# A change to a kernel

A Trainium2 kernel in raw Bass. Each change is traced through the code before it is run; then its result is given, and at the end why.

## The inputs

The reference program's inputs, by name, type and shape:

~~~text
x: float32 [100000, 16]
src: int32 [150000]
dst: int32 [150000]
L0_gnn_W1: float32 [64, 32]
L0_gnn_b1: float32 [64]
L0_gnn_W2: float32 [16, 64]
L0_gnn_b2: float32 [16]
L1_gnn_W_enc0: float32 [16, 128]
L1_gnn_b_enc0: float32 [128]
L1_gnn_W_enc1: float32 [128, 128]
L1_gnn_b_enc1: float32 [128]
L1_gnn_W_conv: float32 [128, 128]
L1_gnn_b_conv: float32 [128]
L1_gnn_ln_g: float32 [128]
L1_gnn_ln_b: float32 [128]
L1_gnn_W_dec0: float32 [128, 128]
L1_gnn_b_dec0: float32 [128]
L1_gnn_W_dec1: float32 [128, 16]
L1_gnn_b_dec1: float32 [16]
~~~

## The kernel

This version passes the check below. Parts that the changes do not touch are left out, as marked.

~~~python
import concourse.bass as bass
from concourse import mybir
from contextlib import ExitStack
F32 = mybir.dt.float32
F16 = mybir.dt.float16
I32 = mybir.dt.int32
ALU = mybir.AluOpType
ACT = mybir.ActivationFunctionType
AX = mybir.AxisListType.X
P = 128
D0 = 16
HID = 64
# ... lines 13 to 16 left out
ET = 8
LN_EPS = 1e-5
FAR = 1 << 20
class Steps:
    def __init__(self, eng, sem):
        self.eng, self.sem, self.base, self.n, self.per = eng, sem, 0, 0, 0
    def begin(self, k):
        if isinstance(k, int) and k == 0:
# ... lines 25 to 33 left out
class Block:
    def __init__(self, i, h, lag):
        back = -((h - lag) // 2)
        self.h = (h - lag) % 2
        self.turn = i - back if isinstance(i, int) else (i + (-back) if back else i)
        self.k = 2 * i + (h - lag)
    def after(self, n):
        return not isinstance(self.k, int) or self.k >= n
def staged(eng, stages, n):
    def at(i, h, wanted):
        for lag, work in stages:
            if wanted(lag):
                work(Block(i, h, lag))
    most = max(lag for lag, _ in stages)
    first = -(-(most + 2) // 2)
    for i in range(min(first, n)):
        for h in range(2):
            at(i, h, lambda lag: 2 * i + h >= lag)
    if n > first:
        with eng.Fori(first, n) as i:
            for h in range(2):
                at(i, h, lambda lag: True)
    for i in range(n, n + (most + 1) // 2):
        for h in range(2):
            at(i, h, lambda lag: 2 * n <= 2 * i + h < 2 * n + lag)
def spread(ap, n):
    return ap.unsqueeze(len(ap.shape)).to_broadcast([*ap.shape, n])
def along(ap, n):
    return ap.unsqueeze(1).to_broadcast([ap.shape[0], n, ap.shape[1]])
def turns(eng, body, n):
    body(0)
    if n > 1:
        with eng.Fori(1, n) as i:
            body(i)
def live_turns(eng, body, more_sb, n):
    more = eng.value_load(more_sb[0:1, 0:1], min_val=0, max_val=n - 1)
    body(0)
    if n > 1:
        with eng.Fori(1, n) as i:
            with eng.If(i <= more):
                body(i)
            eng.nop()
    return more
def wait_apart(eng, sem, value, passed):
    eng.wait_ge(sem, value)
    eng.sem_inc(passed, 1)
def cleared_after(nc, ctx, prefix=""):
    made = []
    def clear():
        nc.clear_and_free_semaphores(made)
        nc.all_engine_barrier()
    ctx.callback(clear)
    def sem(name):
        made.append(nc.alloc_semaphore(prefix + name))
        return made[-1]
    return sem
class Shapes:
    def __init__(self, N, E):
        self.N, self.E = N, E
        unit = 2 * WIDE
        self.S = -(-N // (P * unit)) * unit
        self.NP = P * self.S
        self.PAD = self.NP - 1
        self.TRASH = self.NP
        self.L = -(-E // (P * ET)) * ET
        self.PAIRS = -(-E // (2 * ET * P))
        self.CAP = (self.PAIRS + 1) * 2 * ET * P
        assert N < self.NP and self.S % (2 * SLOTS) == 0 and self.S // 2 <= 512
        assert self.NP + 2 * P < FAR and self.CAP < FAR
def phase_edges(nc, K, z, src, dst, T, x):
    S, L, half = z.S, z.L, z.S // 2
    with ExitStack() as ctx:
        sb = lambda n, s, d: ctx.enter_context(nc.sbuf_tensor(n, s, d))
        sem = lambda n: ctx.enter_context(nc.semaphore(n))
        ends = sb("a_ends", [P, 2, L], I32)
        endf = sb("a_endf", [P, 2, L], F32)
        quo = sb("a_quo", [P, 2, L], F32)
        quo_i = sb("a_quo_i", [P, 2, L], I32)
        tmp = sb("a_tmp", [P, 2, L], F32)
        keys = sb("a_keys", [P, L, 5], F32)
        item = sb("a_item", [P, L, 3], I32)
        kept = sb("a_kept", [P, L], F32)
        rank = sb("a_rank", [P, L], F32)
        onesL = sb("a_onesL", [P, L], F32)
        base = sb("a_base", [P, 4], F32)
        count_f = sb("a_count_f", [P, 2], F32)
        count_i = sb("a_count_i", [P, 2], I32)
        fill = sb("a_fill", [P, 2 * z.CAP // P], I32)
        keyb = [sb(f"a_keyb{h}", [P, ET, 5], F32) for h in range(2)]
# ... lines 123 to 128 stand in the diff
        zero = sb("a_zero", [P, S * D0 // 4], F32)
        zero16 = sb("a_zero16", [P, P], F16)
        ps = [ctx.enter_context(nc.psum_tensor(f"a_ps{j}", [P, 512], F32)) for j in range(6)]
        psb = ctx.enter_context(nc.psum_tensor("a_psb", [P, 4], F32))
        ends_ready = sem("a_ends_ready"); ends_padded = sem("a_ends_padded"); zero_ready = sem("a_zero_ready")
        step = sem("a_step"); totals = sem("a_totals"); bases = sem("a_bases")
        fill_ready = sem("a_fill_ready"); filled = sem("a_filled")
# ... lines 136 to 142 stand in the diff
        block = ctx.enter_context(nc.Block())
        NB = L // ET
        TURN = NB // 2
        full = z.E // L
        rest = z.E - full * L
        nfull = z.N // S
        nrest = z.N - nfull * S
        @block.sync
        def _(sp):
            sp.wait_ge(ends_padded, 1)
            for a, v in enumerate((src, dst)):
                sp.dma_start(ends[0:full, a, :], v[0:full * L].rearrange("(p c) -> p c", c=L)).then_inc(ends_ready, 16)
                sp.dma_start(ends[full:full + 1, a, 0:rest], v[full * L:z.E].rearrange("(p c) -> p c", p=1)).then_inc(ends_ready, 16)
            sp.wait_ge(fill_ready, 1)
            sp.dma_start(T["edges"].rearrange("(p c) w -> p (c w)", p=P), fill[:, :]).then_inc(filled, 16)
            sp.wait_ge(zero_ready, 1)
            for name in ("acc_s", "acc_d"):
                for q in range(4):
                    w = S * D0 // 4
                    sp.dma_start(T[name][0:z.NP, :].rearrange("(p s) f -> p (s f)", s=S)[:, q * w:(q + 1) * w], zero[:, :]).then_inc(zeroed, 16)
                sp.dma_start(T[name][z.NP:z.NP + 2 * P, :].rearrange("(p a) f -> p (a f)", a=2), zero[:, 0:2 * D0]).then_inc(zeroed, 16)
            sp.dma_start(T["acc"][z.NP:z.NP + 2 * P, :].rearrange("(p a) f -> p (a f)", a=2), zero[:, 0:2 * D]).then_inc(zeroed, 16)
            sp.dma_start(T["x"][0:z.N, :], x[:, :]).then_inc(zeroed, 16)
            left = z.NP - z.N
            sp.dma_start(T["x"][z.N:z.NP, :].rearrange("(p c) f -> p (c f)", c=D0), zero[0:left // D0, 0:D0 * D0]).then_inc(zeroed, 16)
            sp.wait_ge(items_ready, 1)
            def body(i):
                for h in range(2):
                    if not isinstance(i, int):
                        sp.wait_ge(self_ready, i * (2 * ET) + (h - 1) * ET)
                    c = (2 * i + h) * ET
                    sp.dma_start(keyb[h][:, :, :], keys[:, bass.ds(c, ET), :]).then_inc(keyb_ready[h], 16)
                    if not isinstance(i, int):
                        sp.wait_ge(packed[h], i * (16 * ET))
                    sp.dma_start(itemb[h][:, :, :], item[:, bass.ds(c, ET), :]).then_inc(itemb_ready[h], 16)
            turns(sp, body, TURN)
            if NB % 2:
                sp.wait_ge(self_ready, (NB - 2) * ET)
                sp.dma_start(keyb[0][:, :, :], keys[:, L - ET:L, :]).then_inc(keyb_ready[0], 16)
                sp.wait_ge(packed[0], TURN * 16 * ET)
                sp.dma_start(itemb[0][:, :, :], item[:, L - ET:L, :]).then_inc(itemb_ready[0], 16)
            sp.wait_ge(attr_ready, 1)
            sp.dma_start(T["attr"].rearrange("(p s) f -> p s f", s=S), attr[:, :, :]).then_inc(stored, 16)
            sp.wait_ge(stored, 16)
            sp.wait_ge(filled, 16)
            sp.wait_ge(zeroed, 16 * 13)
        @block.gpsimd
        def _(pool):
            pool.memset(ends[:, :, :], z.PAD).then_inc(ends_padded, 1)
            pool.memset(fill[:, :], z.PAD).then_inc(fill_ready, 1)
            def scatter(h, n):
                pool.wait_ge(filled, 16)
                wait_apart(pool, itemb_ready[h], n, K["passed"])
                for j in range(ET):
                    pool.indirect_dma_start(
                        T["edges"][:, :], bass.IndirectOffsetOnAxis(ap=itemb[h][:, j, 0:1], axis=0),
                        itemb[h][:, j, 1:3], None, bounds_check=z.CAP - 1, oob_is_err=False,
                    ).then_inc(packed[h], 16)
            def body(i):
                for h in range(2):
                    scatter(h, 16 * (i + 1))
            turns(pool, body, TURN)
            if NB % 2:
                scatter(0, 16 * (TURN + 1))
            pool.wait_ge(packed[0], 16 * ET * ((NB + 1) // 2))
# ... lines 208 to 224 stand in the diff
        @block.vector
        def _(dve):
            v = nc.vector
            st = Steps(dve, step)
            v.memset(zero[:, :], 0.0).then_inc(zero_ready, 1)
            v.memset(onesL[:, :], 1.0)
            st.link(v.memset(zero16[:, :], 0.0))
            dve.wait_ge(ends_ready, 64)
            v.tensor_copy(item[:, :, 1:3].rearrange("p c a -> p a c"), ends[:, :, :])
            st.link(v.tensor_copy(endf[:, :, :], ends[:, :, :]))
            st.link(v.tensor_scalar(quo[:, :, :], endf[:, :, :], 1.0 / S, None, ALU.mult))
            st.link(v.tensor_copy(quo_i[:, :, :], quo[:, :, :]))
            st.link(v.tensor_copy(quo[:, :, :], quo_i[:, :, :]))
            st.link(v.scalar_tensor_tensor(tmp[:, :, :], quo[:, :, :], -float(S), endf[:, :, :], ALU.mult, ALU.add))
            st.link(v.tensor_scalar(tmp[:, :, :], tmp[:, :, :], 0.0, None, ALU.is_lt))
            st.link(v.tensor_tensor(quo[:, :, :], quo[:, :, :], tmp[:, :, :], ALU.subtract))
            st.link(v.scalar_tensor_tensor(tmp[:, :, :], quo[:, :, :], -float(S), endf[:, :, :], ALU.mult, ALU.add))
            st.link(v.tensor_scalar(tmp[:, :, :], tmp[:, :, :], float(S), None, ALU.is_ge))
# ... lines 243 to 249 stand in the diff
            st.link(v.tensor_copy(count_f[:, 0:1], rank[:, L - 1:L]))
            v.tensor_copy(count_f[:, 1:2], rank[:, L - 1:L]).then_inc(totals, 1)
            dve.wait_ge(bases, 1)
            st.link(v.tensor_copy(base[:, 0:2], psb[:, 0:2]))
            st.link(v.tensor_scalar(rank[:, :], rank[:, :], base[:, 0:1], -1.0, ALU.add, ALU.add))
            st.link(v.scalar_tensor_tensor(rank[:, :], keys[:, :, 4], float(FAR), rank[:, :], ALU.mult, ALU.add))
            st.link(v.tensor_copy(item[:, :, 0], rank[:, :]))
            both = 2 * ET * P
            st.link(v.tensor_scalar(base[:, 2:3], base[:, 1:2], -1.0, 0.0, ALU.add, ALU.max))
            st.link(v.tensor_copy(count_i[:, 0:1], base[:, 2:3]))
            st.link(v.tensor_scalar(K["more"][:, :], count_i[:, 0:1], both.bit_length() - 1, None, ALU.logical_shift_right))
            v.tensor_copy(count_i[:, 1:2], K["more"][:, :]).then_inc(items_ready, 1)
            def hot(h, n, first):
                dve.wait_ge(keyb_ready[h], n)
                for j in range(ET):
                    q = j % 2
                    if not (first and h == 0 and j < 2):
# ... lines 267 to 273 stand in the diff
                for h in range(2):
                    hot(h, 16 * (i + 1), isinstance(i, int))
            turns(dve, body, TURN)
            if NB % 2:
                hot.base = TURN * 2 * ET
                hot(0, 16 * (TURN + 1), False)
            dve.wait_ge(hist_done, 1)
            for k in range(3):
                for q in range(2):
                    last = v.tensor_copy(hist[:, k, q * half:(q + 1) * half], ps[2 * k + q][:, 0:half])
            st.link(last)
            st.link(v.tensor_tensor(root[:, 0, :], hist[:, 0, :], hist[:, 1, :], ALU.add))
            v.tensor_scalar(root[:, 0, :], root[:, 0, :], 1e-5, None, ALU.max)
            v.tensor_scalar(root[:, 1, :], hist[:, 1, :], 1.0, None, ALU.add).then_inc(deg_ready, 1)
            dve.wait_ge(roots, 1)
            st.link(v.reciprocal(root[:, :, :], root[:, :, :]))
            v.tensor_copy(attr[:, :, 0:2].rearrange("p s a -> p a s"), root[:, :, :])
            v.tensor_scalar(hist[:, 0, :], hist[:, 2, :], 2.0, None, ALU.mult)
            st.link(v.tensor_scalar(hist[:, 1, :], hist[:, 2, :], 1.0, None, ALU.add))
            st.link(v.tensor_tensor(hist[:, 0:2, :], hist[:, 0:2, :], root[:, :, :], ALU.mult))
            v.tensor_tensor(attr[:, :, 2:4].rearrange("p s a -> p a s"), hist[:, 0:2, :], root[:, :, :], ALU.mult).then_inc(attr_ready, 1)
        @block.tensor
        def _(pe):
            t = nc.tensor
            pe.wait_ge(totals, 1)
            t.matmul(psb[:, 0:1], K["before"][:, :], count_f[:, 0:1], start=True, stop=True)
            t.matmul(psb[:, 1:2], K["ones"][:, :], count_f[:, 1:2], start=True, stop=True).then_inc(bases, 1)
            for j in range(6):
                t.matmul(ps[j][:, 0:half], zero16[:, :], K["iota"][:, 0:half], start=True, stop=False)
            def add(n, j):
                q = j % 2
                pe.wait_ge(hot_ready, n)
                for k, (part, slot) in enumerate(((0, 0), (1, 1), (2, 1))):
                    if k == 2:
                        pe.wait_ge(self_ready, n)
                    for w in range(2):
                        last = t.matmul(ps[2 * k + w][:, 0:half], hot_part[q][:, part, :],
                                        hot_slot[q][:, slot, w * half:(w + 1) * half], start=False, stop=False)
                last.then_inc(hot_used, 1)
            def body(i):
                for j in range(2 * ET):
                    add(i * (2 * ET) + j + 1, j)
            turns(pe, body, TURN)
            if NB % 2:
                for j in range(ET):
                    add(TURN * 2 * ET + j + 1, j)
            for j in range(6):
                last = t.matmul(ps[j][:, 0:half], zero16[:, :], K["iota"][:, 0:half], start=False, stop=True)
            last.then_inc(hist_done, 1)
def phase_constants(nc, K, z, w):
    with ExitStack() as ctx:
        sb = lambda n, s, d: ctx.enter_context(nc.sbuf_tensor(n, s, d))
        sem = cleared_after(nc, ctx)
        wide = sb("c_wide", [P, max(z.S, P)], I32)
        diff = sb("c_diff", [P, P], I32)
        chan = sb("c_chan", [P, ET], I32)
        patterns = sem("c_patterns"); cleared = sem("c_cleared"); loaded = sem("c_loaded")
        made = sem("c_made")
        block = ctx.enter_context(nc.Block())
        @block.gpsimd
        def _(pool):
            pool.iota(wide[:, :], [[1, max(z.S, P)]], base=0, channel_multiplier=0)
            pool.iota(diff[:, :], [[1, P]], base=0, channel_multiplier=-1)
            pool.iota(chan[:, :], [[0, ET // 2], [P, 2]], base=z.TRASH, channel_multiplier=1).then_inc(patterns, 1)
        @block.vector
        def _(dve):
            v = nc.vector
            for name in ("w_ref", "w_ref_out", "w_self_a", "w_self_b", "w_enc0"):
                last = v.memset(K[name][...], 0.0)
            last.then_inc(cleared, 1)
            v.memset(K["ones"][:, :], 1.0)
            v.memset(K["eps"][:, :], LN_EPS)
            dve.wait_ge(patterns, 1)
            v.tensor_copy(K["iota"][:, :], wide[:, :])
            v.tensor_copy(K["trash"][:, :], chan[:, :])
            v.tensor_scalar(K["ident"][:, :], diff[:, :], 0.0, None, ALU.is_equal)
            v.tensor_scalar(K["earlier"][:, :], diff[:, :], 0.0, None, ALU.is_lt)
            v.tensor_scalar(K["before"][:, :], diff[:, :], 0.0, None, ALU.is_gt).then_inc(made, 1)
        @block.sync
        def _(sp):
            n = 0
            def load(out, in_):
                sp.dma_start(out, in_, allow_slow_non_contiguous=True).then_inc(loaded, 16)
            sp.wait_ge(cleared, 1)
            own = w["L0_gnn_W1"][:, 0:D0].rearrange("m k -> k m")
            other = w["L0_gnn_W1"][:, D0:2 * D0].rearrange("m k -> k m")
            W2T = w["L0_gnn_W2"].rearrange("o h -> h o")
            load(K["w_ref"][0:D0, 0:HID], own)
            load(K["w_ref"][0:D0, HID:P], other)
            load(K["w_ref"][TW:TW + D0, 0:HID], other)
            load(K["w_ref"][TW:TW + D0, HID:P], own)
            load(K["w_ref_out"][0:HID, 0:D0], W2T)
            load(K["w_ref_out"][HID:P, D0:2 * D0], W2T)
            n += 6
            for j in range(SLOTS):
                rows = slice(D0 * j, D0 * (j + 1))
                cols = slice(HID * (j % 2), HID * (j % 2 + 1))
                load(K["w_self_a"][rows, j // 2, cols], own)
                load(K["w_self_b"][rows, j // 2, cols], other)
                load(K["w_enc0"][rows, j, :], w["L1_gnn_W_enc0"])
                n += 3
            for a in range(2):
                load(K["b_ref"][HID * a:HID * (a + 1), :], w["L0_gnn_b1"].rearrange("(m a) -> m a", a=1))
                load(K["b_ref_out"][:, D0 * a:D0 * (a + 1)], w["L0_gnn_b2"].partition_broadcast(P))
                n += 2
            for name in ("enc1", "conv", "dec0", "dec1"):
                load(K["w_" + name][:, :], w["L1_gnn_W_" + name])
                n += 1
            for name, col in (("b_enc0", "b_enc0"), ("b_dec0", "b_dec0"), ("b_enc1", "b_enc1_col"),
                              ("ln_g", "ln_g_col"), ("ln_b", "ln_b_col")):
                load(K[col][:, :], w["L1_gnn_" + name].rearrange("(m a) -> m a", a=1))
                n += 1
            for name in ("b_enc1", "b_conv", "b_dec1", "ln_g", "ln_b"):
                load(K[name][:, :], w["L1_gnn_" + name].partition_broadcast(P))
                n += 1
            sp.wait_ge(loaded, 16 * n)
def normalise(v, st, act_turn, x, sums, centred, square, out, width, n):
# ... lines 391 to 399 left out
def phase_rows(nc, K, z, T):
    S, W = z.S, WIDE
    with ExitStack() as ctx:
        sb = lambda n, s, d: ctx.enter_context(nc.sbuf_tensor(n, s, d))
        sem = cleared_after(nc, ctx)
# ... lines 405 to 413 left out
        block = ctx.enter_context(nc.Block())
        TURN = S // (2 * W)
        slots = lambda t, k: t[0:z.NP, :].rearrange("(p s) f -> p s f", s=S)[:, bass.ds(k * W, W), :]
        @block.sync
        def _(sp):
            def body(i):
                for h in range(2):
                    if not isinstance(i, int):
# ... lines 422 to 426 left out
        def _(dve):
            v = nc.vector
            st = Steps(dve, step)
            def body(i):
                st.begin(i)
                for h in range(2):
                    dve.wait_ge(loaded[h], 32 * i + 32)
                    if not isinstance(i, int):
# ... lines 435 to 440 left out
        def _(act):
            def body(i):
                for h in range(2):
                    act.wait_ge(var_ready, 2 * i + h + 1)
                    nc.scalar.activation(sums[:, 3, :], sums[:, 2, :], ACT.Sqrt, bias=K["eps"][:, 0:1],
                                         scale=1.0 / D0).then_inc(root_ready, 1)
# ... lines 447 to 451 left out
def phase_reflect_edges(nc, K, z, T):
    B = ET * P
    with ExitStack() as ctx:
        sb = lambda n, s, d: ctx.enter_context(nc.sbuf_tensor(n, s, d))
        sem = lambda n: ctx.enter_context(nc.semaphore(n))
# ... lines 457 to 465 left out
        first = sb("r_first", [P, 2, ET], F32)
# ... lines 467 to 490 left out
        block = ctx.enter_context(nc.Block())
        rows_of = lambda t, k: t[bass.ds(k * B, B), :].rearrange("(p j) w -> p j w", j=ET)
        @block.sync
        def _(sp):
            def body(i):
                for h in range(2):
                    if not isinstance(i, int):
# ... lines 498 to 538 left out
        def _(pe):
            t = nc.tensor
            def body(i):
                for h in range(2):
                    k = 2 * i + h
                    pe.wait_ge(endf_ready, k + 1)
                    for a in range(2):
                        if not (isinstance(i, int) and h == 0 and a == 0):
# ... lines 547 to 572 left out
        def _(act):
            def body(i):
                for h in range(2):
# ... lines 576 to 579 left out
                    nc.scalar.activation(hid[:, :, :], psH[:, :, :], ACT.Relu, bias=K["b_ref"][:, 0:1]).then_inc(hid_ready, 1)
# ... lines 581 to 586 left out
        def _(dve):
            v = nc.vector
            st = Steps(dve, step)
            def body(i):
                st.begin(i)
                for h in range(2):
                    k = 2 * i + h
                    dve.wait_ge(ends_ready[h], 16 * (i + 1))
                    if not isinstance(i, int):
# ... lines 596 to 600 left out
                    for a in range(2):
                        dve.wait_ge(row_numbers, 2 * k + a + 1)
                        v.tensor_tensor(same[:, a, :, :], psR[:, :, :], spread(endf[:, :, a], P), ALU.is_equal)
                        even = psR[:, :, :].rearrange("p (u q) n -> p u q n", q=2)[:, :, 0, :]
                        odd = endf[:, :, :].rearrange("p (u q) a -> p u q a", q=2)[:, :, 1, a]
                        v.tensor_tensor(cross[:, a, :, :], even, spread(odd, P), ALU.is_equal).then_inc(numbers_used, 1)
# ... lines 607 to 609 left out
                        st.link(v.tensor_reduce(first[:, a, :], early[:, :, :], AX, ALU.max))
                        late = first[:, a, :].rearrange("p (u q) -> p u q", q=2)[:, :, 1]
                        st.link(v.tensor_tensor(late, late, met[:, :], ALU.max))
                    st.link(v.tensor_scalar(first[:, :, :], first[:, :, :], -1.0, 1.0, ALU.mult, ALU.add))
# ... lines 614 to 616 left out
                    st.link(v.tensor_tensor(offset[:, :, :], offset[:, :, :], first[:, :, :], ALU.mult))
# ... lines 618 to 626 left out
                    bias = along(K["b_ref_out"][:, :], ET).rearrange("p j (a f) -> p j a f", a=2)
                    st.link(v.tensor_tensor(vec[:, :, :, :], psV[:, :, :].rearrange("p j (a f) -> p j a f", a=2), bias, ALU.add))
# ... lines 629 to 649 left out
def phase_reflect_nodes(nc, K, z, T):
    S, W, G = z.S, WIDE, WIDE // SLOTS
    with ExitStack() as ctx:
        sb = lambda n, s, d: ctx.enter_context(nc.sbuf_tensor(n, s, d))
        sem = cleared_after(nc, ctx)
# ... lines 655 to 679 left out
        block = ctx.enter_context(nc.Block())
        TURN = S // (2 * W)
# ... lines 682 to 733 left out
        def _(act):
            def serve(b):
                act.wait_ge(hT_ps, b.k + 1)
                nc.scalar.activation(hT[:, :, :], psT[:, 0:G, :], ACT.Copy).then_inc(hT_ready, 1)
                for g in range(G):
# ... lines 739 to 742 left out
                    nc.scalar.activation(hid[q][:, :, :], psH[q][:, :, :], ACT.Relu, bias=K["b_ref"][:, 0:1]).then_inc(hid_ready, 1)
            def root(b):
                act.wait_ge(var_ready, b.k + 1)
                nc.scalar.activation(sums[b.h][:, 3, :], sums[b.h][:, 2, :], ACT.Sqrt, bias=K["eps"][:, 0:1], scale=1.0 / D0).then_inc(root_ready, 1)
            staged(act, [(0, serve), (1, root)], TURN)
        @block.vector
        def _(dve):
# ... lines 750 to 752 left out
            bias = K["b_ref_out"][:, 0:D0]
            def reflect(b):
# ... lines 755 to 759 left out
                v.tensor_tensor(vec[:, :, :], psV[h][:, 0:W, :], along(bias, W), ALU.add).then_inc(vec_used, 1)
# ... lines 761 to 794 left out
        sem = cleared_after(nc, ctx)
# ... lines 796 to 801 left out
        block = ctx.enter_context(nc.Block())
# ... lines 803 to 821 left out
def phase_encode(nc, K, z, T):
    S, W = z.S, SLOTS
    with ExitStack() as ctx:
        sb = lambda n, s, d: ctx.enter_context(nc.sbuf_tensor(n, s, d))
        sem = cleared_after(nc, ctx)
# ... lines 827 to 845 left out
        block = ctx.enter_context(nc.Block())
        TURN = S // (2 * W)
# ... lines 848 to 899 left out
        def _(act):
# ... lines 901 to 905 left out
            def relu(b):
                if b.after(2):
                    act.wait_ge(feat_ps, b.k + (-1))
                for q in range(2):
                    act.wait_ge(hid_ps, b.k * 2 + (q + 1))
                    part = slice(q * W // 2, (q + 1) * W // 2)
                    nc.scalar.activation(hid[b.h][:, part, :], psH[:, part, :], ACT.Relu, bias=K["b_enc0"][:, 0:1]).then_inc(hid_ready, 1)
# ... lines 913 to 941 left out
def phase_spread(nc, K, z, T, layer):
    B = ET * P
    c = f"s{layer}_"
    with ExitStack() as ctx:
        sb = lambda n, s, d: ctx.enter_context(nc.sbuf_tensor(c + n, s, d))
        sem = lambda n: ctx.enter_context(nc.semaphore(c + n))
# ... lines 948 to 960 left out
        block = ctx.enter_context(nc.Block())
        rows_of = lambda t, k: t[bass.ds(k * B, B), :].rearrange("(p j) w -> p j w", j=ET)
        @block.sync
        def _(sp):
            def load_ends(i, h):
                sp.dma_start(ends[h][:, :, :], rows_of(T["edges"], 2 * i + h)).then_inc(ends_ready[h], 16)
            def body(i):
                if isinstance(i, int):
                    load_ends(0, 0)
                    load_ends(0, 1)
                for h in range(2):
                    if not isinstance(i, int):
# ... lines 973 to 1013 left out
        def _(pe):
            t = nc.tensor
            def body(i):
                for h in range(2):
                    k = 2 * i + h
                    pe.wait_ge(plan_ready[h], 16 * (i + 1))
                    if not (isinstance(i, int) and h == 0):
# ... lines 1021 to 1026 left out
                    if not (isinstance(i, int) and h == 0):
# ... lines 1028 to 1035 left out
        def _(dve):
            v = nc.vector
            def body(i):
                for h in range(2):
                    k = 2 * i + h
                    dve.wait_ge(numbers, k + 1)
                    if not (isinstance(i, int) and h == 0):
                        dve.wait_ge(sum_ps, k)
                    for j in range(ET):
                        last = v.tensor_scalar(same[:, j, :], psR[:, j, :], plan[h][:, j, 1:2], plan[h][:, j, 2:3], ALU.is_equal, ALU.mult)
                        if j % 2:
                            last = v.tensor_scalar(cross[:, j // 2, :], psR[:, j - 1, :], plan[h][:, j, 1:2], plan[h][:, j, 2:3], ALU.is_equal, ALU.mult)
# ... lines 1048 to 1050 left out
        def _(act):
            def body(i):
                for h in range(2):
                    k = 2 * i + h
                    if not isinstance(i, int):
# ... lines 1056 to 1059 left out
def phase_convolve(nc, K, z, T, layer, decode):
    S, W = z.S, SLOTS
    c = f"v{layer}_"
    with ExitStack() as ctx:
        sb = lambda n, s, d: ctx.enter_context(nc.sbuf_tensor(c + n, s, d))
        sem = cleared_after(nc, ctx, c)
# ... lines 1066 to 1097 left out
        block = ctx.enter_context(nc.Block())
        TURN = S // (2 * W)
# ... lines 1100 to 1132 left out
        def _(dve):
# ... lines 1134 to 1169 left out
            else:
# ... lines 1171 to 1180 left out
                def scale(b):
# ... lines 1182 to 1187 left out
                staged(dve, [(1, scales), (2, affine), (0, statistics), (3, scale)], TURN)
        @block.scalar
        def _(act):
            def root(b):
                act.wait_ge(var_ready, b.k + 1)
                nc.scalar.activation(mean[b.h][:, 4, :], mean[b.h][:, 3, :], ACT.Sqrt, bias=K["eps"][:, 0:1]).then_inc(root_ready, 1)
            def apply(b):
# ... lines 1195 to 1198 left out
                for j in range(W):
                    last = nc.scalar.activation(norm[h][:, j, :], acc[h][:, j, :], ACT.Identity, bias=mn[:, 1, j:j + 1], scale=mn[:, 5, j:j + 1])
# ... lines 1201 to 1206 left out
            if decode:
                def relu(b):
# ... lines 1209 to 1211 left out
                    nc.scalar.activation(hid[b.h][:, :, :], psD[b.h][:, :, :], ACT.Relu, bias=K["b_dec_n"][:, 0:1]).then_inc(hid_ready, 1)
# ... lines 1213 to 1279 left out
def gnn_kernel(nc, x, src, dst, w, out, stop=99):
# ... lines 1281 to 1292 left out
    with ExitStack() as ctx:
        K = {name: ctx.enter_context(nc.sbuf_tensor("k_" + name, shape, dt)) for name, shape, dt in (
            ("iota", [P, max(z.S, P)], F16), ("ident", [P, P], F32), ("earlier", [P, P], F32),
# ... lines 1296 to 1345 left out
~~~

## The check

Each version is built for the chip and then run in the instruction-level simulator with its race detector on. The run must end, and the outputs must be finite and agree with the reference within bounds. A version can fail by a data race, a semaphore race, a deadlock, NaN or inf, wrong values, a read of memory that it has not written, or a refusal by the build. The simulator fills memory that was never written with NaN and refuses most reads of bytes that still belong to an earlier tile.

## Change 1, to the kernel above

~~~diff
--- before.py
+++ after.py
@@ -123,6 +123,7 @@
         itemb = [sb(f"a_itemb{h}", [P, ET, 3], I32) for h in range(2)]
         hot_slot = [sb(f"a_hot_slot{h}", [P, 2, S], F16) for h in range(2)]
         hot_part = [sb(f"a_hot_part{h}", [P, 3, P], F16) for h in range(2)]
+        away = [sb(f"a_away{h}", [P, P], F16) for h in range(2)]
         hist = sb("a_hist", [P, 3, S], F32)
         attr = sb("a_attr", [P, S, 4], F32)
         root = sb("a_root", [P, 2, S], F32)
@@ -136,7 +137,7 @@
         items_ready = sem("a_items_ready")
         keyb_ready = [sem(f"a_keyb_ready{h}") for h in range(2)]
         itemb_ready = [sem(f"a_itemb_ready{h}") for h in range(2)]
-        hot_ready = sem("a_hot_ready"); self_ready = sem("a_self_ready"); hot_used = sem("a_hot_used")
+        hot_ready = sem("a_hot_ready"); self_ready = sem("a_self_ready"); away_ready = sem("a_away_ready"); hot_used = sem("a_hot_used")
         packed = [sem(f"a_packed{h}") for h in range(2)]
         hist_done = sem("a_hist_done"); roots = sem("a_roots"); deg_ready = sem("a_deg_ready")
         attr_ready = sem("a_attr_ready"); stored = sem("a_stored"); zeroed = sem("a_zeroed")
@@ -208,17 +209,28 @@
             pool.wait_ge(packed[1], 16 * ET * (NB // 2))
         @block.scalar
         def _(act):
+            def far(h, j, n, block, first):
+                if j == 0:
+                    act.wait_ge(keyb_ready[h], block)
+                if not (first and h == 0 and j < 2):
+                    act.wait_ge(hot_used, n - 2)
+                nc.scalar.activation(away[j % 2][:, :], K["iota"][:, 0:P], ACT.Abs, bias=keyb[h][:, j, 2:3]).then_inc(away_ready, 1)
             def mark(n, h, j):
+                act.wait_ge(away_ready, n)
+                nc.scalar.activation(hot_part[j % 2][:, 0, :], away[j % 2][:, :], ACT.Relu, bias=1.0, scale=-1.0)
                 act.wait_ge(hot_ready, n)
                 nc.scalar.activation(hot_part[j % 2][:, 2, :], hot_part[j % 2][:, 1, :], ACT.Copy,
                                      scale=keyb[h][:, j, 4:5]).then_inc(self_ready, 1)
             def body(i):
                 for h in range(2):
                     for j in range(ET):
-                        mark(i * (2 * ET) + (h * ET + j + 1), h, j)
+                        n = i * (2 * ET) + (h * ET + j + 1)
+                        far(h, j, n, 16 * (i + 1), isinstance(i, int))
+                        mark(n, h, j)
             turns(act, body, TURN)
             if NB % 2:
                 for j in range(ET):
+                    far(0, j, TURN * 2 * ET + j + 1, 16 * (TURN + 1), False)
                     mark(TURN * 2 * ET + j + 1, 0, j)
             act.wait_ge(deg_ready, 1)
             nc.scalar.activation(root[:, :, :], root[:, :, :], ACT.Sqrt).then_inc(roots, 1)
@@ -243,7 +255,8 @@
             st.link(v.tensor_tensor(quo[:, :, :], quo[:, :, :], tmp[:, :, :], ALU.add))
             st.link(v.scalar_tensor_tensor(tmp[:, :, :], quo[:, :, :], -float(S), endf[:, :, :], ALU.mult, ALU.add))
             v.tensor_copy(keys[:, :, 0:2].rearrange("p c a -> p a c"), tmp[:, :, :])
-            v.tensor_copy(keys[:, :, 2:4].rearrange("p c a -> p a c"), quo[:, :, :])
+            v.tensor_scalar(keys[:, :, 2], quo[:, 0, :], -1.0, None, ALU.mult)
+            v.tensor_copy(keys[:, :, 3], quo[:, 1, :])
             st.link(v.tensor_tensor(kept[:, :], endf[:, 0, :], endf[:, 1, :], ALU.not_equal))
             v.tensor_scalar(keys[:, :, 4], kept[:, :], -1.0, 1.0, ALU.mult, ALU.add)
             st.link(v.tensor_tensor_scan(rank[:, :], onesL[:, :], kept[:, :], 0.0, ALU.mult, ALU.add))
@@ -267,7 +280,6 @@
                         dve.wait_ge(hot_used, hot.base + ET * h + j - 1)
                     v.tensor_scalar(hot_slot[q][:, 0, :], K["iota"][:, 0:S], keyb[h][:, j, 0:1], None, ALU.is_equal)
                     v.tensor_scalar(hot_slot[q][:, 1, :], K["iota"][:, 0:S], keyb[h][:, j, 1:2], None, ALU.is_equal)
-                    v.tensor_scalar(hot_part[q][:, 0, :], K["iota"][:, 0:P], keyb[h][:, j, 2:3], None, ALU.is_equal)
                     v.tensor_scalar(hot_part[q][:, 1, :], K["iota"][:, 0:P], keyb[h][:, j, 3:4], None, ALU.is_equal).then_inc(hot_ready, 1)
             def body(i):
                 hot.base = i * (2 * ET)
~~~

### Trace

**Step 1. The diff, in order.**
1. Adds `away[0..1]`, each [P, 128] F16, 256 B per partition.
2. Adds semaphore `away_ready`.
3. ACT: new `far` waits on `keyb_ready[h]` and `hot_used`, reads `K["iota"]` and `keyb[h][:, j, 2:3]`, writes `away[j % 2]`, and increments `away_ready`. `mark` waits on `away_ready`, then a new Relu reads `away` and writes `hot_part[q][:, 0, :]` with no increment. The body and the odd tail call `far` before `mark`.
4. DVE: `keys[:, :, 2]` is now `-quo[:, 0, :]`; `keys[:, :, 3]` is copied from `quo[:, 1, :]`.
5. DVE: the `is_equal` that wrote `hot_part[q][:, 0, :]` is removed.

The `tensor` block is not changed.

**Step 2. Space and legality.** Growth is 512 B per partition, which is small. All new operands are in SBUF: `away` F16, `iota` F16, and a [P, 1] F32 bias from `keyb`. ScalarE takes a pointer bias, and Abs and Relu are described as fillers present in every table set. `bias=1.0` is an immediate float. The Trainium skill's ScalarE page allows scale and bias as immediates. How the builder turns a float bias into an operand is not printed, so no verdict rests on it.

**Step 3. Values.** Does the new arithmetic still give a one-hot? For p in 0..127 and row r in 0..127, Abs gives |p - r|, an integer up to 127, exact in F16. Relu(1 - |p - r|) gives 1 at p = r, and 0 elsewhere. A padded end is `PAD = NP - 1`, whose quotient by S is 127, still in range. The sign flip is in column 2 only. In the printed lines `keyb[h][:, j, 2:3]` was read only by the removed DVE line and is now read only by `far`; `keys` columns 4 and 3 keep their meaning. The values are right once the operations are in order.

**Step 4. The rewritten `keys` columns.** The old copy moved a=0 to column 2 and a=1 to column 3. The new pair writes the same two columns. `quo` is complete through earlier `st.link` calls; the last link before the pair covers the second `tmp`, and `quo`'s update was linked one instruction earlier. SP reads `keys` after `items_ready`, which a much later DVE instruction increments; the queue is strict FIFO and linked steps lie between.

**Step 5. `keyb` lifetime.** `far` for edge n reads `keyb[h]`. Can SP overwrite it first? SP waits `self_ready >= i * 16 + (h - 1) * 8`. For i=1, h=0 that is 8: all eight edges of block 0 are marked. `self_ready` n comes from the Copy, which follows `mark`'s wait on `away_ready >= n`, attached to `far` n. So the Abs read is complete before the reload. For h=1, i=1 the wait is 16, which covers the second block likewise. DVE's slot reads and its part 1 read precede `hot_ready` n, which the Copy waits for. Those reads are ordered.

**Step 6. Buffer reuse on ACT, by hand.** n=1 (h=0, j=0): no `hot_used` wait, writes `away[0]`. n=2: `away[1]`, none. n=3: waits `hot_used >= 1`, then rewrites `away[0]`, and Relu rewrites `hot_part[0][:, 0, :]`. PE add 1 increments `hot_used` on its last matmul, and TensorE matmuls complete in program order, so PE's reads for n=1 are over. Middle trip i=1, h=0, j=0: n=17, waits `hot_used >= 15`; same parity as edge 15. Odd tail: n = TURN*16 + 1 waits for n - 2. `away[0]` read by Relu 1 is finished too: Copy 1 follows it in ACT's FIFO, PE add 1 waited for Copy 1's increment, and ACT waited for PE. Write-after-read holds.

**Step 7. Deadlock?** ACT at n needs PE at n-2, which needs `hot_ready` n-2 and `self_ready` n-2. DVE at n needs `hot_used` n-2. Both producers of n-2 have already been passed in program order. `far` at a new block needs `keyb_ready[h]`, whose load depends on `self_ready` values from earlier blocks. For i=1, h=0 SP needs 8, while ACT has done 16. There is no cycle in the printed waits.

**Step 8. Who orders the new Relu write against PE's read?** The removed DVE line wrote `hot_part[q][:, 0, :]` immediately before the instruction with `.then_inc(hot_ready, 1)`, so `hot_ready >= n` covered part 0. Now ACT writes it. PE's code:
- `pe.wait_ge(hot_ready, n)`
- k=0 uses `(part, slot) = (0, 0)`: two matmuls read `hot_part[q][:, 0, :]`
- k=1 uses part 1
- only `if k == 2: pe.wait_ge(self_ready, n)`

For n=1, PE passes `hot_ready >= 1` when DVE has finished two `hot_slot` writes and part 1. None of those waits on ACT: `hot` waits only for `keyb_ready[h]` and `hot_used`. ACT's Abs then Relu run in parallel after the same `keyb_ready[0] >= 16`. The Relu has no increment; the first signal after it is `self_ready`, on the Copy, and PE waits for that only at k=2, after the part 0 matmuls were issued.

**Step 9. Could another chain close it?** PE's wait history at n: `self_ready >= n - 1` from the previous add covers Relu n-1, not Relu n. `hot_ready` n is DVE's alone. DVE's `hot_used >= n - 2` covers Relu n-2 only. `away_ready` is waited on by ACT alone. In the middle, n=17, PE knows Relu 16 finished, and reads part 0 of buffer 0, where Relu 17 is unordered and Relu 15's value may still stand. The same holds in the odd tail. So every edge has an unordered ACT write and PE read of `hot_part[q][:, 0, :]`.

**Step 10. What it would look like without the detector.** At n=1 the bytes may be unwritten, a read of memory that the version has not written; later a stale one-hot gives wrong counts. Either depends on timing. The missing order does not.

**Step 11. Forecast.** The unordered pair exists on every schedule and starts at the first edge; unless PE reads part 0 before Relu 1 has written it, the race detector should meet it first. A read of unwritten memory or wrong histogram values are possible consequences behind it. Values, reuse, `keyb` lifetime and progress all close. The expected failure is a data race between ACT's Relu into `hot_part[q][:, 0, :]` and PE's k=0 matmuls.

Verdict before the run: it fails with a data race (chance of passing: 3 in 100).

### Result

The version failed with a data race.

~~~text
RaceCondition: Single-core race (core 0)
READ(a_hot_part0) without proper synchronization with prior op WRITE(a_hot_part0) which is Activation instruction #2, but this READ is only synchronized with Activation instructions through #0.
Prior Instruction I-397 : ACT Activation wait:S[a_away_ready]>=1 out=[dt.float16@a_hot_part0_set:[[384, 128], [1, 128]]] in=[dt.float16@a_away0_set:[[128, 128], [1, 128]], 1, -1, 0] func=ActivationFunctionType.Relu 
Current Instruction I-983 :  PE Matmult wait:S[a_hot_ready]>=1 out=[dt.float32@a_ps0_set:[[512, 128], [1, 392]]] in=[dt.float16@a_hot_slot0_set:[[1568, 128], [1, 392]], dt.float16@a_hot_part0_set:[[384, 128], [1, 128]]] start_tensor_calc=False stop_tensor_calc=False tile_size=(128, 128) tile_position=(0, 0) 
~~~

## Trying a fix

Steps 8 and 9 found this. I-397 is the Relu writing `a_hot_part0`; I-983 is PE's first k=0 matmul, behind `a_hot_ready` >= 1 only. PE must pass `self_ready` n before part 0; reading part 1 first keeps one group ahead of that wait.

~~~diff
--- before.py
+++ after.py
@@ -316,6 +316,6 @@
                 q = j % 2
                 pe.wait_ge(hot_ready, n)
-                for k, (part, slot) in enumerate(((0, 0), (1, 1), (2, 1))):
-                    if k == 2:
+                for k, part, slot in ((1, 1, 1), (0, 0, 0), (2, 2, 1)):
+                    if k == 0:
                         pe.wait_ge(self_ready, n)
                     for w in range(2):
~~~

The Copy that raises `self_ready` to n follows Relu n in ACT's FIFO, so PE's wait now covers parts 0 and 2, while `hot_ready` covers part 1. Each k keeps its banks, so the sums stay the same, and the k=2 matmul still carries `hot_used`. ACT needs only `hot_used` n - 2, so no cycle appears. No space or semaphore is added. The remaining risk is a fault in the left-out lines or in the Abs values that the race hid. Chance of passing: 91 in 100.

The patched version passed the check.

The pass confirms that the new order closes the race; the patched version was not run on a chip. It cures the fault and keeps the change whole; the part 0 matmuls can no longer run before Copy n. The forecast's "ACT needs only `hot_used` n - 2" is false: the Copy also waits for `hot_ready` n, and `far` for `keyb_ready[h]`. An increment on the Relu, waited on by PE, would serve too.

## Why change 1 failed

The rule that decides the case is that engines run in parallel and only semaphores order them. It is in the Trainium skill's architecture overview, which calls unsynchronised access to one memory a real hazard. Before the change, the DVE `is_equal` for part 0 stood just before the instruction with `.then_inc(hot_ready, 1)`, so that increment covered it. A chip could read unwritten or stale part 0 (not run).

The trace in hindsight. The forecast was right, and steps 8 and 9 decided it. Step 4 has one false count: "the last link before the pair covers the second `tmp`". The linked `scalar_tensor_tensor` just before the `keys` writes is the third that writes `tmp`; the conclusion about `quo` is unaffected. That step also leans on `Steps.link`, whose body is left out. The pass of the patched version, in which `far`, the Relu and the negated key remain, settles under the check the doubts over the float bias of 1.0, the values, buffer reuse and progress. Step 10's unwritten read or stale counts were not run.

To carry over. When a write moves from one engine to another, find each reader of those bytes and check that the new writer's completion is ordered before the read, by a wait on its semaphore or through a chain of waits. The old writer's increment alone no longer shows it.
